# A change to a kernel

A Trainium2 kernel in Tile for eight cores. Each change is traced through the code before it is run; then its result is given, and at the end why.

## The inputs

From the reference program:

~~~python
kernel_name = 'mk_adj_resnorm_d1_adj_r2_8bceb8'
_drawn_inputs = setup_float32
def setup_float32(seed: int=0):
    np.random.seed(seed)
    _w = jnp.asarray
    def _rec_inputs():
        import jax
        import jax.numpy as jnp
        _gk = jax.random.key(0)
        x = -0.0004039 + 1 * jax.random.normal(jax.random.fold_in(_gk, 1), (32, 256, 384), jnp.float32)
        _a = jax.random.bernoulli(jax.random.fold_in(_gk, 2), 0.0625, (32, 256, 256))
        _af = _a.astype(jnp.float32)
        adj = _af
        return (x, adj)
    x, adj = _rec_inputs()
    def _L0_gnn_setup():
        import jax, jax.numpy as jnp
        import numpy as np
        B, S, H, L = (32, 256, 384, 2)
        def _layer_norm(z, a, b, eps=0.001):
            mu = jnp.mean(z, axis=-1, keepdims=True)
            sigma = jnp.std(z, axis=-1, keepdims=True, ddof=1)
            return (z - mu) / (sigma + eps) * a + b
        key = jax.random.key(0)
        ks = jax.random.split(key, 6)
        hidden_state = jax.random.normal(ks[0], (B, S, H), dtype=jnp.float32)
        adjacency_matrix = (jax.random.uniform(ks[1], (B, S, S)) < 0.2).astype(jnp.float32)
        W_left = 0.05 * jax.random.normal(ks[2], (L, H, H), dtype=jnp.float32)
        W_right = 0.05 * jax.random.normal(ks[3], (L, H, H), dtype=jnp.float32)
        W_lin = 0.05 * jax.random.normal(ks[4], (L, H, H), dtype=jnp.float32)
        b_lin = jnp.zeros((L, H), dtype=jnp.float32)
        ln_a = jnp.ones((L, H), dtype=jnp.float32)
        ln_b = jnp.zeros((L, H), dtype=jnp.float32)
        return {'hidden_state': hidden_state, 'adjacency_matrix': adjacency_matrix, 'W_left': W_left, 'W_right': W_right, 'W_lin': W_lin, 'b_lin': b_lin, 'ln_a': ln_a, 'ln_b': ln_b}
    _L0_gnn_all = _L0_gnn_setup()
    _L0_gnn_in = {k: v for k, v in _L0_gnn_all.items() if k in ('W_left', 'W_right', 'W_lin', 'b_lin', 'ln_a', 'ln_b')}
    del _L0_gnn_all
    return {'x': x, 'adj': adj, 'L0_gnn_W_left': _L0_gnn_in['W_left'], 'L0_gnn_W_right': _L0_gnn_in['W_right'], 'L0_gnn_W_lin': _L0_gnn_in['W_lin'], 'L0_gnn_b_lin': _L0_gnn_in['b_lin'], 'L0_gnn_ln_a': _L0_gnn_in['ln_a'], 'L0_gnn_ln_b': _L0_gnn_in['ln_b']}
def setup_float32(seed=0):
    import zlib
    import numpy as np
    out = dict(_drawn_inputs(seed))
    spreads = {'L0_gnn_b_lin': (0.0, 0.1), 'L0_gnn_ln_a': (1.0, 0.2), 'L0_gnn_ln_b': (0.0, 0.1)}
    factors = {}
    for name, (base, spread) in spreads.items():
        noise = np.random.default_rng([zlib.crc32(name.encode()), seed]).standard_normal(out[name].shape)
        drawn = base * np.exp(spread * noise) if base else spread * noise
        out[name] = jnp.asarray(drawn.astype(out[name].dtype))
    for name, factor in factors.items():
        out[name] = (out[name] * factor).astype(out[name].dtype)
    return out
def setup_inputs():
    return {k: jnp.asarray(v).astype(jnp.bfloat16) for k, v in setup_float32(0).items()}
~~~

## The kernel

This version passes the check below.

~~~python
from concourse import bass, mybir
from concourse.libnrt import PhysicalAddress, get_dma_mask_from_physical, logical_to_physical_core_id
BF = mybir.dt.bfloat16
F32 = mybir.dt.float32
ALU = mybir.AluOpType
ACTF = mybir.ActivationFunctionType
NB, S, H, L = 4, 256, 384, 2
KH = H // 128
KS = S // 128
RN = float(H - 1) ** 0.5
def input_shard_spec():
    ax = ("core_a", "core_b", "hbm")
    return {"x": (ax, None, None), "adj": (ax, None, None)}
class Kernel:
    def __init__(self, tc, ins, outs):
        self.tc, self.nc, self.ins, self.out = tc, tc.nc, ins, outs[0]
    def consts(self):
        nc, cp = self.nc, self.const
        self.warm = cp.tile([128, 512], BF, name="warm")
        nc.vector.memset(self.warm[:], 0.0)
        self.ident = cp.tile([128, 128], BF, name="ident")
        nc.gpsimd.memset(self.ident[:], 0.0)
        nc.gpsimd.affine_select(
            out=self.ident[:], in_=self.ident[:], compare_op=ALU.not_equal, fill=1.0,
            base=0, pattern=[[-1, 128]], channel_multiplier=1,
        )
        self.half = cp.tile([128, 2, KS], F32, name="half")
        nc.gpsimd.memset(self.half[:, 0, :], 0.5)
        nc.gpsimd.memset(self.half[:, 1, :], -0.5)
        self.hl = [cp.tile([128, KS, H + 1], BF, name=f"hl{i}") for i in range(3)]
        for t in self.hl:
            nc.gpsimd.memset(t[:, :, H : H + 1], 1.0)
    def warm_up(self, n):
        nc = self.nc
        ps = self.psP.tile([128, 512], F32, name="psw", tag="p")
        for _ in range(n):
            nc.tensor.matmul(ps[:], lhsT=self.warm[:, :128], rhs=self.warm[:], start=True, stop=True)
    def load_x(self, b, eng):
        t = self.const.tile([128, KS, H], BF, name=f"x{b}")
        eng.dma_start(out=t[:], in_=self.ins["x"][b].rearrange("(t p) h -> p t h", p=128))
        self.x[b] = t
    def load_adj(self, b, eng):
        t = self.const.tile([128, KS, S], BF, name=f"adj{b}")
        eng.dma_start(out=t[:], in_=self.ins["adj"][b].rearrange("(t p) j -> p t j", p=128))
        self.adj[b] = t
    def load_w(self, name, l, eng):
        t = self.const.tile([128, KH, H], BF, name=f"{name}{l}")
        eng.dma_start(out=t[:], in_=self.ins[f"L0_gnn_{name}"][l].rearrange("(k p) h -> p k h", p=128))
        self.w[name, l] = t
    def load_row(self, name, l, eng):
        t = self.const.tile([128, H], BF, name=f"row_{name}{l}")
        eng.dma_start(out=t[:], in_=self.ins[f"L0_gnn_{name}"][l : l + 1, :].to_broadcast([128, H]))
        return t
    def load_ab0(self, eng):
        self.ab0_raw = self.const.tile([128, 2, KH], BF, name="ab0_raw")
        with self.nc.allow_non_contiguous_dma(reason="per-partition layernorm parameters"):
            for q, n in enumerate(("ln_a", "ln_b")):
                eng.dma_start(out=self.ab0_raw[:, q, :], in_=self.ins[f"L0_gnn_{n}"][0].rearrange("(k p) -> p k", p=128))
    def prep_blin(self, l):
        nc, cp = self.nc, self.const
        mean = cp.tile([128, 1], F32, name=f"bmean{l}")
        nc.vector.reduce_sum(mean[:], self.blin_raw[l][:], axis=mybir.AxisListType.X)
        nc.vector.tensor_scalar(mean[:], mean[:], 1.0 / H, None, op0=ALU.mult)
        self.blin[l] = cp.tile([128, H], BF, name=f"blin{l}")
        nc.vector.tensor_scalar(self.blin[l][:], self.blin_raw[l][:], mean[:], None, op0=ALU.subtract)
    def prep_ab0(self):
        nc = self.nc
        self.ab0 = self.const.tile([128, 2, KH], F32, name="ab0")
        nc.vector.tensor_copy(self.ab0[:, 1, :], self.ab0_raw[:, 1, :])
        nc.vector.tensor_scalar(self.ab0[:, 0, :], self.ab0_raw[:, 0, :], RN, None, op0=ALU.mult)
    def wlin_pe(self, l):
        nc, cp = self.nc, self.const
        wt = cp.tile([128, KH, H], BF, name=f"wlt_raw{l}")
        sums = cp.tile([128, KH], F32, name=f"wsum{l}")
        for h in range(KH):
            ps = self.psP.tile([128, H], BF, name="pswl", tag="p")
            for o in range(KH):
                nc.tensor.transpose(ps[:, bass.ts(o, 128)], self.w["W_lin", l][:, o, bass.ts(h, 128)], self.ident[:])
            nc.scalar.activation(wt[:, h, :], ps[:], ACTF.Copy, accum_out=sums[:, h : h + 1])
        self.wraw[l] = wt, sums
    def wlin_center(self, l):
        nc = self.nc
        wt, sums = self.wraw[l]
        wc = self.const.tile([128, KH, H], BF, name=f"wlt{l}")
        nc.vector.tensor_scalar(sums[:], sums[:], 1.0 / H, None, op0=ALU.mult)
        for h in range(KH):
            nc.vector.tensor_scalar(wc[:, h, :], wt[:, h, :], sums[:, h : h + 1], None, op0=ALU.subtract)
        self.wlt[l] = wc
    def x_pe(self, b):
        nc = self.nc
        ps = self.psP.tile([128, KH, S], BF, name="psx", tag="p")
        for k in range(KH):
            for t in range(KS):
                nc.tensor.transpose(ps[:, k, bass.ts(t, 128)], self.x[b][:, t, bass.ts(k, 128)], self.ident[:])
        hT = self.work.tile([128, KH, S], BF, name="hT", tag="hT", bufs=5)
        nc.vector.tensor_copy(hT[:], ps[:])
        self.hT[b] = hT
    def adj_pe(self, b):
        nc = self.nc
        adj = self.adj[b]
        ps = self.psP.tile([128, KS, S], BF, name="psa", tag="p")
        for j in range(KS):
            for i in range(KS):
                nc.tensor.transpose(ps[:, j, bass.ts(i, 128)], adj[:, i, bass.ts(j, 128)], self.ident[:])
        adjT = self.const.tile([128, KS, S], BF, name=f"adjT{b}")
        nc.scalar.copy(adjT[:], ps[:])
        m = self.const.tile([128, 6, 128], BF, name=f"mask{b}")
        adj_f = adj[:].rearrange("p t (u c) -> p (t u) c", u=2)
        adjT_f = adjT[:].rearrange("p t (u c) -> p (t u) c", u=2)
        nc.gpsimd.affine_select(
            out=m[:, 0::4, :], in_=adj_f[:, 0::3, :], compare_op=ALU.is_ge, fill=0.0,
            base=-1, pattern=[[0, 2], [1, 128]], channel_multiplier=-1,
        )
        nc.gpsimd.tensor_copy(m[:, 2, :], adj_f[:, 1, :])
        nc.gpsimd.affine_select(
            out=m[:, 1::4, :], in_=adjT_f[:, 0::3, :], compare_op=ALU.is_ge, fill=0.0,
            base=0, pattern=[[0, 2], [-1, 128]], channel_multiplier=1,
        )
        nc.gpsimd.tensor_copy(m[:, 3, :], adjT_f[:, 2, :])
        self.adjT[b], self.mask[b] = adjT, m
    def proj(self, q, mid=None):
        nc = self.nc
        l = q // NB
        hT = self.hT[q]
        pT = self.work.tile([128, KH, 4, 128], BF, name="pT", tag="pT", bufs=2)
        ps = [self.psP.tile([128, 2, 2, 128], F32, name="psp", tag="p") for _ in range(KH)]
        groups = [(h, w) for h in range(KH) for w in range(2)]
        if q == 0:
            groups.sort(key=lambda g: g[1])
        for h, w in groups:
            for o in range(KH):
                nc.tensor.matmul(
                    ps[h][:, :, w, :], lhsT=self.w[("W_right", "W_left")[w], l][:, o, bass.ts(h, 128)],
                    rhs=hT[:, o, :].rearrange("p (t c) -> p t c", t=2), start=(o == 0), stop=(o == KH - 1),
                )
            if w == 1:
                if h == 2 and mid:
                    mid()
                nc.scalar.copy(pT[:, h, :, :], ps[h][:].rearrange("p t q c -> p (t q) c"))
        self.pT[q] = pT
    def hlin(self, q, t):
        nc = self.nc
        l = q // NB
        hl = self.hl[q % 3]
        ps = self.psP.tile([128, 512], F32, name="psh", tag="p")
        for k in range(KH):
            nc.tensor.matmul(
                ps[:, :H], lhsT=self.hT[q][:, k, bass.ts(t, 128)], rhs=self.wlt[l][:, k, :],
                start=(k == 0), stop=(k == KH - 1),
            )
        return lambda: nc.vector.tensor_tensor(hl[:, t, :H], ps[:, :H], self.blin[l][:], op=ALU.add)
    def scores_pe(self, q):
        nc = self.nc
        hT, pT = self.hT[q], self.pT[q]
        ps = self.psU.tile([128, KS, 512], F32, name="psu", tag="u")
        um = self.work.tile([128, 6, 128], BF, name="um", tag="um", bufs=2)
        for j in range(KS):
            for k in range(KH):
                nc.tensor.matmul(
                    ps[:, j, :H], lhsT=hT[:, k, bass.ts(j, 128)],
                    rhs=pT[:, k, j : j + 3, :].rearrange("p c n -> p (c n)"),
                    start=(k == 0), stop=(k == KH - 1),
                )
            nc.vector.tensor_tensor(
                um[:, 3 * j : 3 * j + 3, :], ps[:, j, :H].rearrange("p (c n) -> p c n", n=128),
                self.mask[q % NB][:, 3 * j : 3 * j + 3, :], op=ALU.mult,
            )
        nc.vector.tensor_tensor(um[:, 1:5:3, :], um[:, 0:5:4, :], um[:, 1:6:4, :], op=ALU.add)
        self.um[q] = um
    def exp(self, q, eng):
        nc = self.nc
        e = self.work.tile([128, 4, 128], BF, name="e", tag="e", bufs=2)
        d = self.work.tile([128, KS, S], BF, name="d", tag="d", bufs=3)
        nc.scalar.activation(e[:], self.um[q][:, 1:5, :], ACTF.Exp, scale=float(H) ** -0.5)
        eng.tensor_tensor(
            d[:].rearrange("p j i -> p (j i)"), e[:].rearrange("p c n -> p (c n)"),
            self.adjT[q % NB][:].rearrange("p j i -> p (j i)"), op=ALU.mult,
        )
        self.d[q] = d
    def ctx_pe(self, q):
        nc = self.nc
        d, hl = self.d[q], self.hl[q % 3]
        ps = self.psC.tile([128, KS, 512], F32, name="psc", tag="c")
        for t in range(KS):
            for j in range(KS):
                nc.tensor.matmul(ps[:, t, : H + 1], lhsT=d[:, j, bass.ts(t, 128)], rhs=hl[:, j, :], start=(j == 0), stop=(j == KS - 1))
        self.c[q] = ps
    def stats1(self, q):
        nc = self.nc
        ps = self.c[q]
        st = self.small.tile([128, 5, KS], F32, name="st", tag="st", bufs=4)
        nc.vector.tensor_scalar(st[:, 0, :], ps[:, :, H : H + 1].rearrange("p t o -> p (t o)"), 1e-10, None, op0=ALU.add)
        nc.vector.reciprocal(st[:, 1, :], st[:, 0, :])
        for t in range(KS):
            junk = self.work.tile([128, H], BF, name="junk", tag="junk", bufs=2)
            nc.scalar.activation(junk[:], ps[:, t, :H], ACTF.Square, scale=st[:, 1, t : t + 1], accum_out=st[:, 2, t : t + 1])
        self.st[q] = st
    def stats_pow(self, q):
        st = self.st[q]
        self.nc.gpsimd.tensor_tensor(st[:, 3, :], st[:, 2, :], self.half[:, 0, :], op=ALU.pow)
    def stats2(self, q):
        nc, st = self.nc, self.st[q]
        nc.vector.scalar_tensor_tensor(st[:, 3, :], st[:, 3, :], 1e-3 * RN, st[:, 0, :], op0=ALU.add, op1=ALU.mult)
        nc.vector.reciprocal(st[:, 4, :], st[:, 3, :])
    def scale(self, q, eng):
        nc, ps, st = self.nc, self.c[q], self.st[q]
        z = self.work.tile([128, KS, H], BF, name="z", tag="z", bufs=3)
        for t in range(KS):
            if eng[t] is nc.scalar:
                nc.scalar.activation(z[:, t, :], ps[:, t, :H], ACTF.Copy, scale=st[:, 4, t : t + 1])
            else:
                nc.vector.tensor_scalar(z[:, t, :], ps[:, t, :H], st[:, 4, t : t + 1], None, op0=ALU.mult)
        self.z[q] = z
    def next_h(self, q):
        nc, z = self.nc, self.z[q]
        zp = self.psP.tile([128, KH, S], BF, name="psz", tag="p")
        hT = self.work.tile([128, KH, S], BF, name="hT", tag="hT", bufs=5)
        for k in range(KH):
            for t in range(KS):
                nc.tensor.transpose(zp[:, k, bass.ts(t, 128)], z[:, t, bass.ts(k, 128)], self.ident[:])
        for k in range(KH):
            nc.scalar.activation(hT[:, k, :], zp[:, k, :], ACTF.Relu, scale=self.ab0[:, 0, k : k + 1], bias=self.ab0[:, 1, k : k + 1])
        self.hT[q + NB] = hT
    def fin_a(self, q, ts):
        nc, z = self.nc, self.z[q]
        n = len(ts)
        zz = z[:, ts[0] : ts[0] + n, :].rearrange("p t h -> p (t h)")
        nc.vector.tensor_tensor(zz, zz, self.a1[:, : n * H], op=ALU.mult)
        nc.vector.tensor_tensor(zz, zz, self.b1[:, : n * H], op=ALU.add)
    def fin_b(self, q, ts):
        nc, z, b = self.nc, self.z[q], q % NB
        n = len(ts)
        if q not in self.fs:
            self.fs[q] = (
                self.small.tile([128, KS, 6], F32, name="bs", tag="bs", bufs=3),
                self.small.tile([128, KS, 2], F32, name="mv", tag="mv", bufs=3),
                self.small.tile([128, KS], F32, name="rs", tag="rs", bufs=3),
            )
        bs, mv, rs = self.fs[q]
        zz = z[:, ts[0] : ts[0] + n, :].rearrange("p t h -> p (t h)")
        xx = self.x[b][:, ts[0] : ts[0] + n, :].rearrange("p t h -> p (t h)")
        nc.vector.tensor_scalar(zz, zz, 0.0, None, op0=ALU.max)
        nc.vector.tensor_tensor(zz, zz, xx, op=ALU.add)
        for t in ts:
            nc.vector.bn_stats(bs[:, t, :], z[:, t, :])
            nc.vector.bn_aggr(mv[:, t, :], bs[:, t, :])
        sl = slice(ts[0], ts[0] + n)
        nc.vector.tensor_scalar(rs[:, sl], mv[:, sl, 1], 1e-5, None, op0=ALU.add)
        nc.gpsimd.tensor_tensor(rs[:, sl], rs[:, sl], self.half[:, 1, sl], op=ALU.pow)
    def fin_c(self, q, ts, eng):
        z, b = self.z[q], q % NB
        bs, mv, rs = self.fs[q]
        for t in ts:
            eng.tensor_scalar(self.mine[b][:, t, :], z[:, t, :], mv[:, t, 0:1], rs[:, t : t + 1], op0=ALU.subtract, op1=ALU.mult)
    def run(self):
        tc, nc = self.tc, self.nc
        ET = mybir.EngineType
        with (
            tc.sbuf_pool(name="const", bufs=1) as self.const,
            tc.sbuf_pool(name="work", bufs=2) as self.work,
            tc.sbuf_pool(name="small", bufs=3) as self.small,
            tc.psum_pool(name="psP", bufs=4) as self.psP,
            tc.psum_pool(name="psU", bufs=1) as self.psU,
            tc.psum_pool(name="psC", bufs=1) as self.psC,
        ):
            self.every = self.const.tile([128, NB, 8, KS * H], BF, name="every")
            self.mine = [self.const.tile([128, KS, H], BF, name=f"mine{b}") for b in range(NB)]
            self.w, self.wlt, self.wraw, self.x, self.adj, self.blin = {}, {}, {}, {}, {}, {}
            self.hT, self.pT, self.um, self.d, self.c, self.st, self.z, self.fs = ({} for _ in range(8))
            self.adjT, self.mask = {}, {}
            with tc.collective(replica_groups=[list(range(8))], shared_outs=[self.every[:]], sems=NB + 1) as self.cc:
                with tc.manual_schedule(engines={ET.PE, ET.DVE, ET.Activation, ET.Pool}):
                    self.load()
                    self.pipeline()
    def load(self):
        nc = self.nc
        sp, act = nc.sync, nc.scalar
        self.load_x(0, sp)
        self.load_w("W_right", 0, act)
        self.load_w("W_left", 0, sp)
        self.load_w("W_lin", 0, act)
        self.consts()
        self.load_adj(0, sp)
        self.load_x(1, sp)
        self.blin_raw = [self.load_row("b_lin", 0, sp), None]
        self.load_adj(1, sp)
        self.load_x(2, sp)
        self.load_w("W_lin", 1, sp)
        self.load_adj(2, sp)
        self.load_ab0(sp)
        self.load_x(3, sp)
        self.load_adj(3, sp)
        self.load_w("W_right", 1, sp)
        self.load_w("W_left", 1, sp)
        self.blin_raw[1] = self.load_row("b_lin", 1, sp)
        self.a1_raw = self.load_row("ln_a", 1, sp)
        self.b1_raw = self.load_row("ln_b", 1, sp)
    def prep_ab1(self):
        nc = self.nc
        self.a1 = self.const.tile([128, KS * H], BF, name="a1")
        self.b1 = self.const.tile([128, KS * H], BF, name="b1")
        for t in range(KS):
            nc.vector.tensor_scalar(self.a1[:, bass.ts(t, H)], self.a1_raw[:], RN, None, op0=ALU.mult)
            nc.vector.tensor_copy(self.b1[:, bass.ts(t, H)], self.b1_raw[:])
    def pipeline(self):
        nc = self.nc
        dve, act, pool = nc.vector, nc.scalar, nc.gpsimd
        nq = NB * L
        both = [0, 1]
        self.warm_up(6)
        self.x_pe(0)
        for q in range(nq):
            l1 = q - 2 >= NB
            if q >= 1:
                self.scores_pe(q - 1)
            if q >= 2:
                self.stats_pow(q - 2)
                self.stats2(q - 2)
            if q >= 1:
                self.exp(q - 1, pool)
            if l1:
                self.proj(q, lambda: self.scale(q - 2, [act, act]))
            else:
                self.proj(q)
                if q >= 2:
                    self.scale(q - 2, [dve, dve])
            if q - 3 >= NB:
                self.fin_b(q - 3, both)
                self.fin_c(q - 3, both, pool)
                self.send(q - 3 - NB, both, q - 3 - NB)
            if q == 0:
                self.wlin_pe(0)
                self.adj_pe(0)
                self.x_pe(1)
                self.wlin_center(0)
                self.prep_blin(0)
            elif q < NB:
                self.adj_pe(q)
            if q < nq - 1:
                for t in both:
                    self.hlin(q, t)()
                if 0 < q < NB - 1:
                    self.x_pe(q + 1)
                if 0 <= q - 2 < NB:
                    self.next_h(q - 2)
                if q >= 1:
                    self.ctx_pe(q - 1)
                if l1:
                    self.fin_a(q - 2, both)
                if q >= 1:
                    self.stats1(q - 1)
                if q == 1:
                    self.wlin_pe(1)
                    self.wlin_center(1)
                    self.prep_ab0()
                if q == 3:
                    self.prep_blin(1)
                    self.prep_ab1()
            else:
                ev = self.hlin(q, 0)
                ev()
                self.scores_pe(q)
                ev = self.hlin(q, 1)
                ev()
                self.ctx_pe(q - 1)
                self.exp(q, dve)
                self.fin_a(q - 2, both)
                self.stats1(q - 1)
                self.ctx_pe(q)
        self.fin_b(nq - 3, both)
        self.fin_c(nq - 3, both, pool)
        self.stats_pow(nq - 2)
        self.stats2(nq - 2)
        self.scale(nq - 2, [dve, act])
        self.send(NB - 3, both, NB - 3)
        self.stats1(nq - 1)
        self.stats_pow(nq - 1)
        self.fin_a(nq - 2, both)
        self.stats2(nq - 1)
        self.scale(nq - 1, [act, act])
        self.fin_b(nq - 2, both)
        self.fin_c(nq - 2, both, dve)
        self.fin_a(nq - 1, [0])
        self.fin_b(nq - 1, [0])
        self.fin_a(nq - 1, [1])
        self.fin_c(nq - 1, [0], dve)
        self.fin_b(nq - 1, [1])
        self.send(NB - 2, both, NB - 2)
        self.send(NB - 1, [0], NB - 1)
        self.fin_c(nq - 1, [1], dve)
        self.send(NB - 1, [1], NB)
    def send(self, b, ts, sem):
        tc, nc, cc = self.tc, self.nc, self.cc
        ET = mybir.EngineType
        lo, hi = ts[0] * H, (ts[-1] + 1) * H
        src = self.mine[b][:].rearrange("p t h -> p (t h)")[:, lo:hi]
        for arm in tc.SwitchCoreId([ET.Pool, ET.SP], n=128):
            r = arm.logical % 8
            root = logical_to_physical_core_id(arm.logical - r, arm.node_id_4)
            if r:
                pa = PhysicalAddress.from_phys(root, node_id=arm.node_id_4)
                cc.remote_dma(
                    self.every[:, b, r, lo:hi], src, remote_sem=cc.sems[sem], pid=pa.pnc, routing_id=pa.rid,
                    dma_engine_mask=get_dma_mask_from_physical(arm.pa.phys, root),
                )
            else:
                cc.wait_entry_barrier(synchronizes=[])
                n = 0
                for k in range(1, 8):
                    phys = logical_to_physical_core_id(arm.logical + k, arm.node_id_4)
                    n += get_dma_mask_from_physical(phys, root).bit_count()
                rows = self.out.rearrange("(r b) (t p) h -> b p r t h", b=NB, p=128)
                nc.sync.dma_start(out=rows[b, :, 0, ts[0] : ts[-1] + 1, :], in_=self.mine[b][:, ts[0] : ts[-1] + 1, :])
                cc.wait_inc(cc.sems[sem], n, acquire=[self.every[:, b, :, lo:hi]])
                for t in ts:
                    nc.sync.dma_start(out=rows[b, :, 1:8, t, :], in_=self.every[:, b, 1:8, bass.ts(t, H)])
def kernel(tc, ins, outs):
    Kernel(tc, ins, outs).run()
~~~

## The check

Each version is built for the chip and then run in the instruction-level simulator with its race detector on. The run must end, and the outputs must be finite and agree with the reference within bounds. A version can fail by a data race, a semaphore race, a deadlock, NaN or inf, wrong values, a read of memory that it has not written, or a refusal by the build. The simulator fills memory that was never written with NaN and refuses most reads of bytes that still belong to an earlier tile. Tile gives a tile its slot at its first write; tiles of one tag take their slots in the order in which the code first writes them, while other ready work may be reordered; a deadlock over slots is found when the kernel is built.

## Change 1, to the kernel above

~~~diff
--- before.py
+++ after.py
@@ -68,23 +68,27 @@
         self.ab0 = self.const.tile([128, 2, KH], F32, name="ab0")
         nc.vector.tensor_copy(self.ab0[:, 1, :], self.ab0_raw[:, 1, :])
         nc.vector.tensor_scalar(self.ab0[:, 0, :], self.ab0_raw[:, 0, :], RN, None, op0=ALU.mult)
-    def wlin_pe(self, l):
-        nc, cp = self.nc, self.const
-        wt = cp.tile([128, KH, H], BF, name=f"wlt_raw{l}")
-        sums = cp.tile([128, KH], F32, name=f"wsum{l}")
+    def wlin(self, l):
+        nc = self.nc
+        w = self.w["W_lin", l]
+        wc = self.const.tile([128, KH, H], BF, name=f"wlt{l}")
+        mean = self.const.tile([128, KH], F32, name=f"wmean{l}")
+        pm = self.psC.tile([128, KH], F32, name="pswm", tag="c")
         for h in range(KH):
-            ps = self.psP.tile([128, H], BF, name="pswl", tag="p")
             for o in range(KH):
-                nc.tensor.transpose(ps[:, bass.ts(o, 128)], self.w["W_lin", l][:, o, bass.ts(h, 128)], self.ident[:])
-            nc.scalar.activation(wt[:, h, :], ps[:], ACTF.Copy, accum_out=sums[:, h : h + 1])
-        self.wraw[l] = wt, sums
-    def wlin_center(self, l):
-        nc = self.nc
-        wt, sums = self.wraw[l]
-        wc = self.const.tile([128, KH, H], BF, name=f"wlt{l}")
-        nc.vector.tensor_scalar(sums[:], sums[:], 1.0 / H, None, op0=ALU.mult)
+                nc.tensor.matmul(
+                    pm[:, h : h + 1], lhsT=w[:, o, bass.ts(h, 128)], rhs=self.hl[0][:, 0, H : H + 1],
+                    start=(o == 0), stop=(o == KH - 1),
+                )
+        nc.vector.tensor_scalar(mean[:], pm[:], 1.0 / H, None, op0=ALU.mult)
         for h in range(KH):
-            nc.vector.tensor_scalar(wc[:, h, :], wt[:, h, :], sums[:, h : h + 1], None, op0=ALU.subtract)
+            if h < 2:
+                ps = self.psU.tile([128, H], BF, name="pswl", tag="u")
+            else:
+                ps = self.psC.tile([128, H], BF, name="pswl", tag="c")
+            for o in range(KH):
+                nc.tensor.transpose(ps[:, bass.ts(o, 128)], w[:, o, bass.ts(h, 128)], self.ident[:])
+            nc.vector.tensor_scalar(wc[:, h, :], ps[:], mean[:, h : h + 1], None, op0=ALU.subtract)
         self.wlt[l] = wc
     def x_pe(self, b):
         nc = self.nc
@@ -103,7 +107,7 @@
             for i in range(KS):
                 nc.tensor.transpose(ps[:, j, bass.ts(i, 128)], adj[:, i, bass.ts(j, 128)], self.ident[:])
         adjT = self.const.tile([128, KS, S], BF, name=f"adjT{b}")
-        nc.scalar.copy(adjT[:], ps[:])
+        nc.vector.tensor_copy(adjT[:], ps[:])
         m = self.const.tile([128, 6, 128], BF, name=f"mask{b}")
         adj_f = adj[:].rearrange("p t (u c) -> p (t u) c", u=2)
         adjT_f = adjT[:].rearrange("p t (u c) -> p (t u) c", u=2)
@@ -136,7 +140,11 @@
             if w == 1:
                 if h == 2 and mid:
                     mid()
-                nc.scalar.copy(pT[:, h, :, :], ps[h][:].rearrange("p t q c -> p (t q) c"))
+                src = ps[h][:].rearrange("p t q c -> p (t q) c")
+                if q == 0 and h == 1:
+                    nc.vector.tensor_copy(pT[:, h, :, :], src)
+                else:
+                    nc.scalar.copy(pT[:, h, :, :], src)
         self.pT[q] = pT
     def hlin(self, q, t):
         nc = self.nc
@@ -152,17 +160,17 @@
     def scores_pe(self, q):
         nc = self.nc
         hT, pT = self.hT[q], self.pT[q]
-        ps = self.psU.tile([128, KS, 512], F32, name="psu", tag="u")
         um = self.work.tile([128, 6, 128], BF, name="um", tag="um", bufs=2)
         for j in range(KS):
+            ps = self.psU.tile([128, 512], F32, name="psu", tag="u")
             for k in range(KH):
                 nc.tensor.matmul(
-                    ps[:, j, :H], lhsT=hT[:, k, bass.ts(j, 128)],
+                    ps[:, :H], lhsT=hT[:, k, bass.ts(j, 128)],
                     rhs=pT[:, k, j : j + 3, :].rearrange("p c n -> p (c n)"),
                     start=(k == 0), stop=(k == KH - 1),
                 )
             nc.vector.tensor_tensor(
-                um[:, 3 * j : 3 * j + 3, :], ps[:, j, :H].rearrange("p (c n) -> p c n", n=128),
+                um[:, 3 * j : 3 * j + 3, :], ps[:, :H].rearrange("p (c n) -> p c n", n=128),
                 self.mask[q % NB][:, 3 * j : 3 * j + 3, :], op=ALU.mult,
             )
         nc.vector.tensor_tensor(um[:, 1:5:3, :], um[:, 0:5:4, :], um[:, 1:6:4, :], op=ALU.add)
@@ -180,20 +188,22 @@
     def ctx_pe(self, q):
         nc = self.nc
         d, hl = self.d[q], self.hl[q % 3]
-        ps = self.psC.tile([128, KS, 512], F32, name="psc", tag="c")
+        ps = []
         for t in range(KS):
+            ps.append(self.psC.tile([128, 512], F32, name="psc", tag="c"))
             for j in range(KS):
-                nc.tensor.matmul(ps[:, t, : H + 1], lhsT=d[:, j, bass.ts(t, 128)], rhs=hl[:, j, :], start=(j == 0), stop=(j == KS - 1))
+                nc.tensor.matmul(ps[t][:, : H + 1], lhsT=d[:, j, bass.ts(t, 128)], rhs=hl[:, j, :], start=(j == 0), stop=(j == KS - 1))
         self.c[q] = ps
     def stats1(self, q):
         nc = self.nc
         ps = self.c[q]
         st = self.small.tile([128, 5, KS], F32, name="st", tag="st", bufs=4)
-        nc.vector.tensor_scalar(st[:, 0, :], ps[:, :, H : H + 1].rearrange("p t o -> p (t o)"), 1e-10, None, op0=ALU.add)
+        for t in range(KS):
+            nc.vector.tensor_scalar(st[:, 0, t : t + 1], ps[t][:, H : H + 1], 1e-10, None, op0=ALU.add)
         nc.vector.reciprocal(st[:, 1, :], st[:, 0, :])
         for t in range(KS):
             junk = self.work.tile([128, H], BF, name="junk", tag="junk", bufs=2)
-            nc.scalar.activation(junk[:], ps[:, t, :H], ACTF.Square, scale=st[:, 1, t : t + 1], accum_out=st[:, 2, t : t + 1])
+            nc.scalar.activation(junk[:], ps[t][:, :H], ACTF.Square, scale=st[:, 1, t : t + 1], accum_out=st[:, 2, t : t + 1])
         self.st[q] = st
     def stats_pow(self, q):
         st = self.st[q]
@@ -207,9 +217,9 @@
         z = self.work.tile([128, KS, H], BF, name="z", tag="z", bufs=3)
         for t in range(KS):
             if eng[t] is nc.scalar:
-                nc.scalar.activation(z[:, t, :], ps[:, t, :H], ACTF.Copy, scale=st[:, 4, t : t + 1])
-            else:
-                nc.vector.tensor_scalar(z[:, t, :], ps[:, t, :H], st[:, 4, t : t + 1], None, op0=ALU.mult)
+                nc.scalar.activation(z[:, t, :], ps[t][:, :H], ACTF.Copy, scale=st[:, 4, t : t + 1])
+            else:
+                nc.vector.tensor_scalar(z[:, t, :], ps[t][:, :H], st[:, 4, t : t + 1], None, op0=ALU.mult)
         self.z[q] = z
     def next_h(self, q):
         nc, z = self.nc, self.z[q]
@@ -221,37 +231,44 @@
         for k in range(KH):
             nc.scalar.activation(hT[:, k, :], zp[:, k, :], ACTF.Relu, scale=self.ab0[:, 0, k : k + 1], bias=self.ab0[:, 1, k : k + 1])
         self.hT[q + NB] = hT
-    def fin_a(self, q, ts):
+    def fin_a(self, q, ts, eng):
         nc, z = self.nc, self.z[q]
-        n = len(ts)
-        zz = z[:, ts[0] : ts[0] + n, :].rearrange("p t h -> p (t h)")
-        nc.vector.tensor_tensor(zz, zz, self.a1[:, : n * H], op=ALU.mult)
-        nc.vector.tensor_tensor(zz, zz, self.b1[:, : n * H], op=ALU.add)
+        for t in ts:
+            nc.vector.tensor_tensor(z[:, t, :], z[:, t, :], self.a1[:], op=ALU.mult)
+        for t in ts:
+            eng.tensor_tensor(z[:, t, :], z[:, t, :], self.b1[:], op=ALU.add)
     def fin_b(self, q, ts):
         nc, z, b = self.nc, self.z[q], q % NB
-        n = len(ts)
         if q not in self.fs:
             self.fs[q] = (
                 self.small.tile([128, KS, 6], F32, name="bs", tag="bs", bufs=3),
                 self.small.tile([128, KS, 2], F32, name="mv", tag="mv", bufs=3),
-                self.small.tile([128, KS], F32, name="rs", tag="rs", bufs=3),
+                self.small.tile([128, 2, KS], F32, name="rs", tag="rs", bufs=3),
             )
         bs, mv, rs = self.fs[q]
-        zz = z[:, ts[0] : ts[0] + n, :].rearrange("p t h -> p (t h)")
-        xx = self.x[b][:, ts[0] : ts[0] + n, :].rearrange("p t h -> p (t h)")
-        nc.vector.tensor_scalar(zz, zz, 0.0, None, op0=ALU.max)
-        nc.vector.tensor_tensor(zz, zz, xx, op=ALU.add)
+        sl = slice(ts[0], ts[-1] + 1)
+        for t in ts:
+            nc.vector.tensor_scalar(z[:, t, :], z[:, t, :], 0.0, None, op0=ALU.max)
+        for t in ts:
+            nc.vector.tensor_tensor(z[:, t, :], z[:, t, :], self.x[b][:, t, :], op=ALU.add)
         for t in ts:
             nc.vector.bn_stats(bs[:, t, :], z[:, t, :])
+        for t in ts:
             nc.vector.bn_aggr(mv[:, t, :], bs[:, t, :])
-        sl = slice(ts[0], ts[0] + n)
-        nc.vector.tensor_scalar(rs[:, sl], mv[:, sl, 1], 1e-5, None, op0=ALU.add)
-        nc.gpsimd.tensor_tensor(rs[:, sl], rs[:, sl], self.half[:, 1, sl], op=ALU.pow)
+        nc.vector.tensor_scalar(rs[:, 0, sl], mv[:, sl, 1], 1e-5, None, op0=ALU.add)
+        nc.gpsimd.tensor_tensor(rs[:, 0, sl], rs[:, 0, sl], self.half[:, 1, sl], op=ALU.pow)
     def fin_c(self, q, ts, eng):
-        z, b = self.z[q], q % NB
+        nc, z, b = self.nc, self.z[q], q % NB
         bs, mv, rs = self.fs[q]
-        for t in ts:
-            eng.tensor_scalar(self.mine[b][:, t, :], z[:, t, :], mv[:, t, 0:1], rs[:, t : t + 1], op0=ALU.subtract, op1=ALU.mult)
+        sl = slice(ts[0], ts[-1] + 1)
+        if eng is nc.scalar:
+            nc.vector.scalar_tensor_tensor(rs[:, 1, sl], mv[:, sl, 0], -1.0, rs[:, 0, sl], op0=ALU.mult, op1=ALU.mult)
+        for t in ts:
+            o = self.mine[b][:, t, :]
+            if eng is nc.scalar:
+                nc.scalar.activation(o, z[:, t, :], ACTF.Identity, scale=rs[:, 0, t : t + 1], bias=rs[:, 1, t : t + 1])
+            else:
+                nc.vector.tensor_scalar(o, z[:, t, :], mv[:, t, 0:1], rs[:, 0, t : t + 1], op0=ALU.subtract, op1=ALU.mult)
     def run(self):
         tc, nc = self.tc, self.nc
         ET = mybir.EngineType
@@ -260,12 +277,12 @@
             tc.sbuf_pool(name="work", bufs=2) as self.work,
             tc.sbuf_pool(name="small", bufs=3) as self.small,
             tc.psum_pool(name="psP", bufs=4) as self.psP,
-            tc.psum_pool(name="psU", bufs=1) as self.psU,
-            tc.psum_pool(name="psC", bufs=1) as self.psC,
+            tc.psum_pool(name="psU", bufs=2) as self.psU,
+            tc.psum_pool(name="psC", bufs=2) as self.psC,
         ):
             self.every = self.const.tile([128, NB, 8, KS * H], BF, name="every")
             self.mine = [self.const.tile([128, KS, H], BF, name=f"mine{b}") for b in range(NB)]
-            self.w, self.wlt, self.wraw, self.x, self.adj, self.blin = {}, {}, {}, {}, {}, {}
+            self.w, self.wlt, self.x, self.adj, self.blin = {}, {}, {}, {}, {}
             self.hT, self.pT, self.um, self.d, self.c, self.st, self.z, self.fs = ({} for _ in range(8))
             self.adjT, self.mask = {}, {}
             with tc.collective(replica_groups=[list(range(8))], shared_outs=[self.every[:]], sems=NB + 1) as self.cc:
@@ -296,28 +313,32 @@
         self.a1_raw = self.load_row("ln_a", 1, sp)
         self.b1_raw = self.load_row("ln_b", 1, sp)
     def prep_ab1(self):
-        nc = self.nc
-        self.a1 = self.const.tile([128, KS * H], BF, name="a1")
-        self.b1 = self.const.tile([128, KS * H], BF, name="b1")
-        for t in range(KS):
-            nc.vector.tensor_scalar(self.a1[:, bass.ts(t, H)], self.a1_raw[:], RN, None, op0=ALU.mult)
-            nc.vector.tensor_copy(self.b1[:, bass.ts(t, H)], self.b1_raw[:])
+        self.a1 = self.const.tile([128, H], BF, name="a1")
+        self.b1 = self.b1_raw
+        self.nc.vector.tensor_scalar(self.a1[:], self.a1_raw[:], RN, None, op0=ALU.mult)
     def pipeline(self):
         nc = self.nc
         dve, act, pool = nc.vector, nc.scalar, nc.gpsimd
         nq = NB * L
         both = [0, 1]
-        self.warm_up(6)
+        self.warm_up(4)
         self.x_pe(0)
-        for q in range(nq):
+        self.warm_up(1)
+        self.proj(0)
+        self.wlin(0)
+        self.adj_pe(0)
+        self.x_pe(1)
+        self.prep_blin(0)
+        for q in range(1, nq):
             l1 = q - 2 >= NB
-            if q >= 1:
-                self.scores_pe(q - 1)
+            self.scores_pe(q - 1)
             if q >= 2:
                 self.stats_pow(q - 2)
                 self.stats2(q - 2)
-            if q >= 1:
-                self.exp(q - 1, pool)
+            self.exp(q - 1, pool)
+            if q == 1:
+                for t in both:
+                    self.hlin(0, t)()
             if l1:
                 self.proj(q, lambda: self.scale(q - 2, [act, act]))
             else:
@@ -326,66 +347,56 @@
                     self.scale(q - 2, [dve, dve])
             if q - 3 >= NB:
                 self.fin_b(q - 3, both)
-                self.fin_c(q - 3, both, pool)
-                self.send(q - 3 - NB, both, q - 3 - NB)
-            if q == 0:
-                self.wlin_pe(0)
-                self.adj_pe(0)
-                self.x_pe(1)
-                self.wlin_center(0)
-                self.prep_blin(0)
-            elif q < NB:
+                self.fin_c(q - 3, both, act)
+            if q < NB:
                 self.adj_pe(q)
             if q < nq - 1:
                 for t in both:
                     self.hlin(q, t)()
-                if 0 < q < NB - 1:
+                if q < NB - 1:
                     self.x_pe(q + 1)
                 if 0 <= q - 2 < NB:
                     self.next_h(q - 2)
-                if q >= 1:
-                    self.ctx_pe(q - 1)
+                self.ctx_pe(q - 1)
                 if l1:
-                    self.fin_a(q - 2, both)
-                if q >= 1:
-                    self.stats1(q - 1)
+                    self.fin_a(q - 2, both, pool)
+                self.stats1(q - 1)
+                if q - 3 >= NB:
+                    self.send(q - 3 - NB, both, q - 3 - NB)
                 if q == 1:
-                    self.wlin_pe(1)
-                    self.wlin_center(1)
+                    self.wlin(1)
                     self.prep_ab0()
                 if q == 3:
                     self.prep_blin(1)
                     self.prep_ab1()
             else:
-                ev = self.hlin(q, 0)
-                ev()
+                self.hlin(q, 0)()
                 self.scores_pe(q)
-                ev = self.hlin(q, 1)
-                ev()
+                self.hlin(q, 1)()
                 self.ctx_pe(q - 1)
+                self.fin_a(q - 2, both, pool)
                 self.exp(q, dve)
-                self.fin_a(q - 2, both)
                 self.stats1(q - 1)
                 self.ctx_pe(q)
-        self.fin_b(nq - 3, both)
-        self.fin_c(nq - 3, both, pool)
+        self.send(NB - 4, both, NB - 4)
         self.stats_pow(nq - 2)
         self.stats2(nq - 2)
-        self.scale(nq - 2, [dve, act])
-        self.send(NB - 3, both, NB - 3)
+        self.scale(nq - 2, [act, act])
         self.stats1(nq - 1)
+        self.fin_b(nq - 3, both)
+        self.fin_c(nq - 3, both, act)
         self.stats_pow(nq - 1)
-        self.fin_a(nq - 2, both)
         self.stats2(nq - 1)
         self.scale(nq - 1, [act, act])
+        self.send(NB - 3, both, NB - 3)
+        self.fin_a(nq - 2, both, dve)
         self.fin_b(nq - 2, both)
-        self.fin_c(nq - 2, both, dve)
-        self.fin_a(nq - 1, [0])
+        self.fin_a(nq - 1, both, dve)
+        self.fin_c(nq - 2, both, act)
         self.fin_b(nq - 1, [0])
-        self.fin_a(nq - 1, [1])
-        self.fin_c(nq - 1, [0], dve)
         self.fin_b(nq - 1, [1])
         self.send(NB - 2, both, NB - 2)
+        self.fin_c(nq - 1, [0], dve)
         self.send(NB - 1, [0], NB - 1)
         self.fin_c(nq - 1, [1], dve)
         self.send(NB - 1, [1], NB)
~~~

### Trace

1. The diff, hunk by hunk.
- `wlin` replaces `wlin_pe` and `wlin_center`. It takes `pm` from psC tag "c", two `pswl` tiles from psU tag "u" and a third from psC tag "c".
- `adj_pe` copies `adjT` on the Vector engine, and `proj` at q=0 moves the h=1 copy there.
- `scores_pe` takes one [128, 512] fp32 tile of tag "u" per j.
- `ctx_pe` takes one tile of tag "c" per t and keeps a list; `stats1` and `scale` index that list.
- `fin_a` works per t and takes an engine. `fin_b` grows `rs` to [128, 2, KS]. `fin_c` gains a ScalarE form.
- psU and psC go to `bufs=2`; `wraw` goes.
- `prep_ab1` shrinks `a1` to [128, H] and aliases `b1` to the raw row.
- `pipeline` moves q=0 in front of the loop, delays `hlin(0)`, moves the sends and calls `wlin(1)` at q=1.

2. PSUM space. psP has 4 slots of one bank (`psp` is 2*2*128*4 = 2048 bytes). psU was one slot of 2 banks and is now 2 slots of one; psC likewise. The total is 4 + 2 + 2 = 8 banks, which is all there are. It fits.

3. Does the new mean equal the old one? The old sum ran over the free axis of the transposed weight, 384 output rows for each input h. The new one is `lhsT=w[:, o, bass.ts(h, 128)]` against `rhs=self.hl[0][:, 0, H : H + 1]`, a [128, 1] column of ones, over o = 0..2. That gives 384 terms for each h. The ones come from `nc.gpsimd.memset(t[:, :, H : H + 1], 1.0)` in `consts`, before any use, and `hlin` writes only `:H`. The three groups in one bank run one after another, each closed before the next starts. The Trainium skill's PSUM page says a clear drops bits and keeps data, so finished columns survive. The value is right.

4. Operands of `fin_a`, `fin_b` and `fin_c`. Pool adds `self.b1[:]` to `z`, both in SBUF, so the ban on Pool in PSUM is not met. `rs[:, 0, sl]` is written by the add of 1e-5, then by pow; `rs[:, 1, sl]` is written by `scalar_tensor_tensor` as -mean*rs before the `Identity` activation reads it as bias. (z - m)*r equals r*z - m*r. The `a1` row [128, H] matches `z[:, t, :]`; `b1_raw` is loaded in `load`. These close.

5. Sends. In the loop `send` stands under `q < nq - 1` with `q - 3 >= NB`, so q >= 7 and q < 7, which never holds. After the loop come b = 0, 1, 2, 3 with semaphores 0, 1, 2, 3 and 4. Each is used once, after its `fin_c`: `fin_c(4)` stands at q=7, `fin_c(5)` and `fin_c(6)` in the tail. No count changes.

6. Slots of tag "c" from the start. `wlin(0)` first writes `pm` (slot 0), then `pswl` for h=2 (slot 1). Their readers are `mean` and `wc`, both on the Vector engine inside `wlin(0)`. Its `u` tiles take slots 0 and 1. Both pools are free again once the Vector engine has passed `wlin(0)`, and nothing there waits for later work.

7. Iteration q=1, in order: `scores_pe(0)`, `exp(0)`, `hlin(0, t)`, `proj(1)`, `adj_pe(1)`, `hlin(1, t)`, `x_pe(2)`, `ctx_pe(0)`, `stats1(0)`, `wlin(1)`, `prep_ab0`. `scores_pe(0)` takes u slots 0 and 1, each read once by `um`. `ctx_pe(0)` takes c slot 0 for t=0 and slot 1 for t=1, and stores both in `self.c[0]`.

8. Who still reads those two tiles after q=1? `stats1(0)` reads column H and then `ps[t][:, :H]`. The last reader is `scale(0)`, `nc.vector.tensor_scalar(z[:, t, :], ps[t][:, :H], ...)`, called in iteration q=2 by `if q >= 2: self.scale(q - 2, [dve, dve])`. A tile is released only after all its accessors, so both c slots stay taken until `scale(0)` has run at q=2.

9. What does `wlin(1)` need at q=1? `pm = self.psC.tile([128, KH], F32, name="pswm", tag="c")` is the third live tile of a tag with two slots. Its first write is the matmul with h=0, o=0, which must wait for `scale(0)` t=0 on the Vector engine.

10. Can `scale(0)` run before that matmul? `with tc.manual_schedule(engines={ET.PE, ET.DVE, ET.Activation, ET.Pool})` covers the whole pipeline, which by its name keeps these four queues in the code's order. The Vector order is then `stats1(0)` ops, then `nc.vector.tensor_scalar(mean[:], pm[:], ...)` of `wlin(1)`, three `wc` subtractions, `prep_ab0`, and only in q=2 `stats2(0)` and `scale(0)`. `mean` waits for the `pm` matmuls on PE. Those wait for the slot, the slot waits for `scale(0)`, and `scale(0)` stands behind `mean` in the same queue. The Trainium skill's VectorE FIFO rule (PSUM page) rules out the later instruction passing the earlier one. That is a cycle.

11. Is there a way out through the second slot? t=1 sits in slot 1 and is also read by `scale(0)`, so neither is free. The replaced code took these transposes from psP tag "p", whose tiles were read at once, so it had no such tie. The later h=2 `pswl` of `wlin(1)` has the same need.

12. Do other places with tag "c" cycle too? In q=2, `scale(0)` precedes `ctx_pe(1)`: fine. At q=7, `ctx_pe(7)` waits for `scale(6)`, which stands after the loop on ScalarE. Before `scale(6)`, no ScalarE, Vector or Pool work needs `ctx_pe(7)`; `stats1(7)` follows it. So the tail is free of cycles, and only `wlin(1)` is caught.

13. Slots of `z` (3): `scale(7)` needs `z` of 4, whose last reader `fin_c(4)` stands at q=7. No tie. Slots of tag "p" in `proj` are unchanged.

14. Weighing: values, operands, space and semaphores close. The third "c" tile at q=1 is certain under code order, with its releasing reader behind its own consumer on the Vector queue. The build should find the slot cycle before anything runs. The only doubt is whether the manual schedule would let `scale(0)` move ahead. The forecast is a deadlock.

Verdict before the run: it deadlocks (chance of passing: 7 in 100).

### Result

The version deadlocked.

~~~text
concourse.bass_interp.DeadlockException: Deadlock detected!
Tile pswm_370 (needed by I-371, InstMatmult from kernel.py::79) is waiting for a slot of tag 'c' of pool 'psC' (bufs=2); all of that tag's slots are held by psc_354, psc_357.
If the tiles on a line above must be live at the same time, raise bufs= for their tag or give some of them another tag.
Core 0, ins I-372, InstMatmult from kernel.py::79 deadlocked waiting for instruction I-371, InstMatmult from kernel.py::79 to start in instruction I-372
Core 0, ins I-373, InstMatmult from kernel.py::79 deadlocked waiting for instruction I-372, InstMatmult from kernel.py::79 to start in instruction I-373
~~~

## Trying a fix

Steps 8 to 10 found this: `psc_354` and `psc_357` are the two tiles of `ctx_pe(0)`, and `pswm_370`, first written by I-371, is the third of tag 'c'. `wlin(1)` has to run while both slots are free, which holds just before `ctx_pe(0)`.

~~~diff
--- before.py
+++ after.py
@@ -358,4 +358,6 @@
                 if 0 <= q - 2 < NB:
                     self.next_h(q - 2)
+                if q == 1:
+                    self.wlin(1)
                 self.ctx_pe(q - 1)
                 if l1:
@@ -365,5 +367,4 @@
                     self.send(q - 3 - NB, both, q - 3 - NB)
                 if q == 1:
-                    self.wlin(1)
                     self.prep_ab0()
                 if q == 3:
~~~

Before `ctx_pe(0)` both 'c' slots are free, and `pm` and the third `pswl` are read by the Vector engine inside `wlin(1)`, so `ctx_pe(0)` waits only for earlier work. The 'u' tiles are likewise freed by earlier reads. No tile or byte is added. `W_lin` 1 is loaded without compute work in front of it. The remaining risk is a second fault in the rewritten tail or sends; the later slot waits all point backward. Chance of passing: 88 in 100.

The patched version passed the check.

The run confirms that the deadlock is gone and the check passes; the patched version was not run on a chip. The patch cures the fault. It gives up `ctx_pe(0)` standing ahead of `wlin(1)` in the queues. "`wlin(1)` has to run while both slots are free" is too strong: one free slot of tag 'c' would do, since `mean` reads `pm` before the third `pswl` needs a slot, and on another tag it would need none. Just before `ctx_pe(0)` is also not the only place: it could stand in q=2 between `scale(0)` and `ctx_pe(1)`. That place in q=2 was not run. "The later slot waits all point backward" is false: `ctx_pe(7)` waits for `scale(6)`, which the code calls after it, as step 12 says. That wait ends because nothing in front of `scale(6)` needs `ctx_pe(7)`.

## Why change 1 failed

The deciding rule, which the message prints, is that a tile waits while live tiles hold all slots of its tag. Under code order such a wait can end only if the releasing reader does not stand behind work that needs the waiting tile. Before the change these lines were protected because the transposes used tag "p", whose tiles were read soon after they were filled, and the sums came from ScalarE's `accum_out` and needed no PSUM tile.

On a chip. The build stops while the instructions are being ordered, so no program exists and nothing reaches a chip.

The trace in hindsight. The forecast was right, and steps 8 to 10 decided it. The deadlock settles the doubt in step 14 about `scale(0)` moving ahead. Step 10 read the kept order from the name of `manual_schedule`. Step 11's further need, the h=2 `pswl`, was not tested alone: the patched version moves the whole call of `wlin(1)`, and that tile with it.

To carry over. When a scratch tile is put on a PSUM tag that a pipeline already uses, count the tiles of that tag still live at each call of the helper. If they hold all slots, check whether the reader that must free one stands in its queue behind work that needs the scratch tile, directly or through another engine.
